# A change to a kernel

A Trainium2 kernel in raw Bass. Each change is traced through the code before it is run; then its result is given, and at the end why.

## The inputs

From the reference program:

~~~python
kernel_name = 'mk_conv_attn_hybrid_d2_conv_nhwc256_r2_672dbb'
~~~

The reference program's inputs, by name, type and shape:

~~~text
x: float32 [4, 32, 32, 128]
L0_conv_v_w: float32 [128, 256]
L0_conv_v_b: float32 [256]
L0_conv_qd_w: float32 [128, 144]
L0_conv_qd_b: float32 [144]
L0_conv_qs_w: float32 [128, 72]
L0_conv_qw_w: float32 [128, 72]
L0_conv_qw_b: float32 [72]
L0_conv_out_w: float32 [256, 128]
L0_conv_out_b: float32 [128]
L0_conv_prior: float32 [1, 1, 1, 1, 9, 2]
L0_conv_dscale: float32 [1, 1, 1, 8, 1, 1]
L1_attn_W_x: float32 [256, 128]
L1_attn_b_x: float32 [256]
L1_attn_W_slice: float32 [32, 32]
L1_attn_b_slice: float32 [32]
L1_attn_W_temp: float32 [1, 32]
L1_attn_b_temp: float32 [1]
L1_attn_W_out: float32 [128, 256]
L1_attn_b_out: float32 [128]
L1_ffn_Wr: float32 [128, 8]
L1_ffn_br: float32 [8]
L1_ffn_ln_g: float32 [8, 128]
L1_ffn_ln_b: float32 [8, 128]
L1_ffn_W1: float32 [8, 128, 512]
L1_ffn_b1: float32 [8, 512]
L1_ffn_W2: float32 [8, 512, 128]
L1_ffn_b2: float32 [8, 128]
~~~

## The kernel

This version passes the check below. Parts that the changes do not touch are left out, as marked.

~~~python
from contextlib import ExitStack
from collections import namedtuple
import concourse.bass as bass
from concourse import mybir
F32 = mybir.dt.float32
I32 = mybir.dt.int32
U32 = mybir.dt.uint32
ALU = mybir.AluOpType
ACT = mybir.ActivationFunctionType
AX = mybir.AxisListType.X
P = 128
B, HH, WW, C = 4, 32, 32, 128
N = HH * WW
NT = N // P
# ... lines 15 to 19 left out
HALF_ROWS = 64
# ... lines 21 to 39 left out
HG, S, DH = 4, 32, 32
LOG_NEG_LOG_EPS = 2.625792
EPS = 1e-5
E, HID = 8, 512
HJ = HID // P
EJ = E * HJ
TOP = 2
# ... lines 47 to 111 left out
xn_ready xt_turned xt_copied router_summed router_chain exp_ready gate_chain gate_done gate_turned
gateT_copied b2_summed b2_added
sort_consts rows_zeroed own_chain ranks_summed rank_chain slots_ready tiles_ready columns_ready rows_sorted
# ... lines 115 to 144 left out
    at = slot - first
    return range(count * at // slots, count * (at + 1) // slots) if 0 <= at < slots else range(0)
def conv_attn_moe(nc, t_in, out):
    x_d = t_in["x"].rearrange("b h w c -> (b h w) c").rearrange("(b t p) c -> b p t c", t=NT, p=P)
    out_d = out.rearrange("b h w c -> (b h w) c").rearrange("(b t p) c -> b p t c", t=NT, p=P)
    with ExitStack() as ctx:
        def sb(name, shape, dt=F32):
            return ctx.enter_context(nc.sbuf_tensor(name, shape, dt))
# ... lines 153 to 158 left out
        sorted_dram = nc.dram_tensor("sorted_rows", [ROWS * P, C], F32, kind="Internal").ap()
        expert_dram = nc.dram_tensor("expert_rows", [ROWS * P, C], F32, kind="Internal").ap()
        values_dram = nc.dram_tensor("group_values", [B, G, N, GC], F32, kind="Internal").ap()
        ident = sb("ident", [P, P])
# ... lines 163 to 165 left out
        wq = sb("wq", [C, COLS])
        wv = sb("wv", [C, G * GC])
# ... lines 168 to 171 left out
        outw = sb("outw", [P, G, C])
        outb_b = sb("outb_b", [P, C])
        boutb_b = sb("boutb_b", [P, C])
# ... lines 175 to 179 left out
        wxT = sb("wxT", [C, 256])
        woutT = sb("woutT", [P, 2, C])
        wt_col = sb("wt_col", [P, 1])
        wc = sb("wc", [C, 2 * P])
        wtc = sb("wtc", [C, 2 * DH])
        wr = sb("wr", [C, E])
        br_b = sb("br_b", [P, E])
        lngT = sb("lngT", [C, E])
# ... lines 188 to 194 stand in the diff
        pos = sb("pos", [P, 2, SET_TILES * K])
        row_i = sb("row_i", [P, 2], I32)
        row_f = sb("row_f", [P, 1])
        pick = sb("pick", [P, NV])
# ... lines 199 to 202 left out
        ones = sb("ones", [P, P])
        earlier = sb("earlier", [P, P])
        before_e = sb("before_e", [P, E, E])
        full_tiles = sb("full_tiles", [P, E])
        x_tok = sb("x_tok", [P, TILES, C])
# ... lines 208 to 215 left out
        at = [0]
        def part(n):
            at[0] += n
            assert at[0] <= REGION, at[0]
            return region[:, at[0] - n:at[0]]
        xwide = part(N + 8)
        xnorm = xwide[:, 0:N]
        xdiff = part(N)
        v_flat = part(NT * G * GC)
        v_sb = v_flat.rearrange("p (t m) -> p t m", t=NT)
        q_flat = part(4 * QN)[0:SETS, :]
        q_all = q_flat.rearrange("p (q g i a k) -> p q g i a k", q=4, g=G, i=NI, a=NA)
        turn_flat = part(G * KINDS * P)
# ... lines 229 to 231 left out
        row_diff = ring_flat[:, G * KINDS * SETS:G * KINDS * SETS + N]
# ... lines 233 to 248 left out
        at[0] = 0
        tn_tok = part(NT * C).rearrange("p (t c) -> p t c", t=NT)
        tnT = part(N)
# ... lines 252 to 255 left out
        woven_slices = slices(part(512), part(512), part(2 * N), part(NT * 256), *(part(2 * P) for _ in range(4)))
        x_flat = xsb[:, :, :, :, :].rearrange("p d s v x -> p (d s v x)")
        y_flat = ysb[:, :, :, :, :].rearrange("p d s u y -> p (d s u y)")
        last_slices = slices(y_flat[:, 0:512], y_flat[:, 512:1024], x_flat[:, 0:2 * N], x_flat[:, 2 * N:4 * N],
                             *(y_flat[:, 1024 + 2 * P * i:1024 + 2 * P * (i + 1)] for i in range(4)))
# ... lines 261 to 267 stand in the diff
        row_marks = part(TOP * NT * E).rearrange("p (c t e) -> p c t e", c=TOP, e=E)
        tile_marks = part(E * E).rearrange("p (i e) -> p i e", e=E)
        owner = part(ROWS * E).rearrange("p (i e) -> p i e", e=E)
        owner_col = part(ROWS * HJ * E).rearrange("p (i j e) -> p i j e", j=HJ, e=E)
        assert at[0] <= REGION - ROWS * C - ROWS * P - 2 * HID
        at[0] = REGION - ROWS * C - ROWS * P - 2 * HID
        xsT = part(ROWS * P).rearrange("p (i n) -> p i n", i=ROWS)
        hT = part(2 * HID).rearrange("p (r j n) -> p r j n", r=2, j=HJ)
        rows_in = region[:, REGION - ROWS * C:REGION].rearrange("p (i c) -> p i c", i=ROWS)
        assert at[0] <= REGION - ROWS * C
        last_rows = x_flat[:, 0:ROWS * C].rearrange("p (i c) -> p i c", i=ROWS)
        last_xsT = x_flat[:, ROWS * C:ROWS * (C + P)].rearrange("p (i n) -> p i n", i=ROWS)
# ... lines 280 to 307 left out
        a_norm = sb("a_norm", [P, 2])
        a_rn = sb("a_rn", [P, 2])
        a_sc = sb("a_sc", [P, 2])
        gate = sb("gate", [P, NT, E])
# ... lines 312 to 317 stand in the diff
        row_no = sb("row_no", [P, 2, TOP * NT], U32)
        reached = sb("reached", [P, ROWS, E + 1])
        owner_f = sb("owner_f", [P, ROWS])
        owner_no = sb("owner_no", [P, 2, ROWS], I32)
# ... lines 322 to 324 left out
        g_w = sb("g_w", [P, 2, TOP, NT])
# ... lines 326 to 330 left out
        g_e = sb("g_e", [P, NT])
        g_den = sb("g_den", [P, NT])
        ps = ctx.enter_context(nc.psum_tensor("ps", [P, 8, 512], F32))
# ... lines 334 to 339 left out
        def pcol(bank, t):
            return ps[:, bank + t // 4, (t % 4) * P:(t % 4 + 1) * P]
# ... lines 342 to 345 left out
        def bank_of(b, use):
            return 6 if b < B - 1 else (4, 2, 0)[use % 3]
# ... lines 348 to 351 left out
        def ring_of(b, i):
            r = i % RING
            return r, b * len(range(r, ROWS, RING)) + i // RING + 1
        def ring_part(b, i, w):
# ... lines 356 to 361 stand in the diff
            return 6 if b else 6 - 2 * h
        def project_bank(ig):
            return 6 if ig < IMAGES_GROUPS - 1 else 4
        def rows_of(ig):
# ... lines 366 to 386 left out
        def _(sp):
            def load(dst, src, which="rest"):
                loads[which] += 1
                sp.dma_start(dst, src).then_inc(s.weights_loaded if which == "rest" else s.conv_weights_loaded, 16)
            def bc(ap, n, rows=P):
                return ap.rearrange("(o n) -> o n", o=1).broadcast_to([rows, n])
            def load_conv_weights():
                nk = G * K
                load(wd_raw, t_in["L0_conv_qd_w"], "conv")
                load(wq[:, 2 * nk:3 * nk], t_in["L0_conv_qs_w"], "conv")
                load(wq[:, 3 * nk:4 * nk], t_in["L0_conv_qw_w"], "conv")
                load(wv[:, :], t_in["L0_conv_v_w"], "conv")
                load(bd_raw, bc(t_in["L0_conv_qd_b"], 2 * nk), "conv")
                load(prior_b[:, :, :].rearrange("p k d -> p (k d)"),
                     bc(t_in["L0_conv_prior"].rearrange("a b c d k x -> (a b c d k x)"), 2 * K), "conv")
                load(dscale_b[:, :], bc(t_in["L0_conv_dscale"].rearrange("a b c g k x -> (a b c g k x)"), G), "conv")
                load(qbias[:, 3 * nk:4 * nk], bc(t_in["L0_conv_qw_b"], nk), "conv")
                load(outb_b[:, :], bc(t_in["L0_conv_out_b"], C), "conv")
                for j in range(4):
                    load(outw[j * GC:(j + 1) * GC, :, :],
                         t_in["L0_conv_out_w"].rearrange("(g c) o -> c g o", g=G), "conv")
                sp.wait_ge(s.constants_made, EARLY_CLEAR)
                load(vbias[0:1, :], bc(t_in["L0_conv_v_b"], G * GC, 1), "conv")
            def load_other_weights():
                load(wx_raw, t_in["L1_attn_W_x"].rearrange("(h p) c -> p h c", p=P))
                load(wout_raw, t_in["L1_attn_W_out"])
                for h in range(HG):
                    load(ws_raw[h * S:(h + 1) * S, :].rearrange("p (j d) -> p j d", j=HG),
                         t_in["L1_attn_W_slice"].rearrange("g (o d) -> g o d", o=1).broadcast_to([S, HG, DH]))
                load(lng, t_in["L1_ffn_ln_g"])
                load(lnb, t_in["L1_ffn_ln_b"])
                load(b1_raw, t_in["L1_ffn_b1"].rearrange("e (j p) -> (e j) p", p=P))
                load(boutb_b[:, :], bc(t_in["L1_attn_b_out"], C))
                load(bx_b[:, :], bc(t_in["L1_attn_b_x"], 256))
                with nc.allow_non_contiguous_dma(reason="bias columns of a few hundred numbers"):
                    load(bx_col[:, :], t_in["L1_attn_b_x"].rearrange("(h p) -> p h", p=P))
                    for h in range(HG):
                        load(bslice_raw[h * S:(h + 1) * S, :], t_in["L1_attn_b_slice"].rearrange("(p o) -> p o", o=1))
                        load(wt_col[h * S:(h + 1) * S, :], t_in["L1_attn_W_temp"].rearrange("o p -> p o"))
# ... lines 426 to 432 stand in the diff
                  .then_inc(s.rows_zeroed, 16)
            def store_values(b):
                sp.wait_ge(s.columns_biased, COLUMN_STEPS * b + 1)
                sp.wait_ge(s.values_copied, (NT - 1) * (b + 1))
# ... lines 437 to 465 left out
            def load_weights(b, i):
# ... lines 467 to 474 left out
                sp.dma_start(ring_part(b, i, 0), t_in["L1_ffn_W1"][bass.ds(e, 1), :, :].rearrange("e d h -> d (e h)"))\
                  .then_inc(ring_loaded[r], 16)
                sp.dma_start(ring_part(b, i, 1).rearrange("p (j d) -> p j d", j=HJ),
                             t_in["L1_ffn_W2"][bass.ds(e, 1), :, :].rearrange("e (j p) d -> p (e j) d", p=P))\
                  .then_inc(ring_loaded[r], 16)
            def load_experts():
                sp.wait_ge(s.out_summed, IMAGES_GROUPS)
                for e in range(E):
                    sp.dma_start(resident[:, e, 0, :], t_in["L1_ffn_W1"][e]).then_inc(s.experts_resident, 16)
                    sp.dma_start(resident[:, e, 1, :].rearrange("p (j d) -> p j d", j=HJ),
                                 t_in["L1_ffn_W2"][e].rearrange("(j p) d -> p j d", p=P))\
# ... lines 486 to 544 left out
        def _(pl):
            pl.memset(ident[:, :], 0.0).then_inc(s.constants_made, 1)
            pl.memset(gn_avg[:, :], 1.0 / GN_GROUP).then_inc(s.constants_made, 1)
            pl.wait_ge(s.constants_made, 2)
            pl.affine_select(out=ident[:, :], in_=ident[:, :], compare_op=ALU.not_equal, fill=1.0, base=0,
# ... lines 550 to 569 left out
            for u in range(NU):
                other = slice((1 - u) * NV * K, (2 - u) * NV * K)
                pl.memset(turn_in[:, :, 2 + u, :, other], 0.0).then_inc(s.constants_made, 1)
            pl.memset(xwide[:, N:N + 8], 0.0).then_inc(s.constants_made, 1)
# ... lines 574 to 579 left out
                    pl.wait_ge(s.constants_made, 18 + q)
                v = head_pick[:, :].rearrange("p (j g) -> p j g", g=S)
                pl.affine_select(out=v, in_=v, compare_op=ALU.not_equal, fill=1.0, base=-32 * q,
                                 pattern=[[-S // HG, HG], [0, S]], channel_multiplier=1).then_inc(s.constants_made, 1)
# ... lines 584 to 589 stand in the diff
            pl.affine_select(out=earlier[:, :], in_=earlier[:, :], compare_op=ALU.is_gt, fill=0.0, base=0,
                             pattern=[[1, P]], channel_multiplier=-1).then_inc(s.sort_consts, 1)
            def sort_rows(b, m):
                c, t = m // NT, m % NT
# ... lines 594 to 617 left out
            def y_distances(ch):
# ... lines 619 to 623 left out
                pl.tensor_tensor(ysb[:, ch % DEPTH, 0:sets, NU - 1, :],
                                 rows_of(ig)[:, 1, first:first + sets].rearrange("p (s o) -> p s o", o=1)
                                 .broadcast_to([P, sets, GRID]),
                                 count[:, :].rearrange("p (o q) -> p o q", o=1).broadcast_to([P, sets, GRID]),
                                 ALU.subtract).then_inc(s.y_away, 1)
            def weigh(ch):
                ig, first, sets = chunk_of(ch)
                pl.wait_ge(s.y_within, ch + 1)
                for u in range(NU):
                    pl.tensor_tensor(ysb[:, ch % DEPTH, 0:sets, u, :], ysb[:, ch % DEPTH, 0:sets, NU - 1, :],
                                     rows_of(ig)[:, 2 + u, first:first + sets].rearrange("p (s o) -> p s o", o=1)
                                     .broadcast_to([P, sets, GRID]), ALU.mult).then_inc(s.y_ready, 1)
# ... lines 636 to 652 left out
        def _(pe):
            later_steps = [later for slot in range(SLOTS) for later in prep_steps(PE_PREP, slot)]
            def prepare(b, step):
# ... lines 656 to 661 left out
                if step == 0:
                    pe.wait_ge(s.x_first_loaded if b == 0 else s.x_rest_loaded, 16 if b == 0 else 16 * (B - 1))
                    for t in range(NT):
                        last = pe.transpose(pcol(6, t), x_tok[:, b * NT + t, :], ident[:, :])
# ... lines 666 to 712 left out
            def turn_weights():
# ... lines 714 to 722 left out
                pe.transpose(ps[:, 7, 2 * P:2 * P + EJ], b1_raw, ident[0:EJ, 0:EJ]).then_inc(s.ffn_turned, 1)
# ... lines 724 to 738 left out
            def products(n):
# ... lines 740 to 743 left out
                for q in range(pairs):
                    for j in range(NJ):
                        col = (before + q) * NJ + j
                        for i in range(NI):
                            rows = slice(HALF_ROWS * i, HALF_ROWS * i + HALF_ROWS)
                            last = pe.matmul(ps[64 * j:64 * j + 64, bank + i, NV * GRID * q:NV * GRID * (q + 1)],
# ... lines 750 to 752 left out
                                             skip_group_check=True)
                last.then_inc(s.a_summed, 1)
            def contract(ig):
# ... lines 756 to 758 left out
                for k in range(xs):
                    for d in range(4):
                        for j in range(4):
                            rows, jc = slice(32 * j, 32 * j + 32), (j + d) % 4
# ... lines 763 to 836 left out
            def attend(b, step):
                woven = b < B - 1
                if step == "turn_tn":
# ... lines 840 to 845 left out
                    for t in range(NT):
                        last = pe.transpose(pcol(bank_of(b, 0), t), tn_tok[:, t, :], ident[:, :])
                    last.then_inc(s.tn_turned, 1)
                elif step == "temps":
                    pe.wait_ge(s.tnT_copied, b + 1)
                    for i in range(4):
                        h, c = i // 2, i % 2
                        last = pe.matmul(ps[32 * i:32 * i + 32, bank_of(b, 3), :], wtc[:, h * DH:(h + 1) * DH],
                                         tnT[:, c * 512:(c + 1) * 512], start=True, stop=True)
                    last.then_inc(s.temps_summed, 1)
                elif step[:-1] == "logits":
# ... lines 857 to 864 left out
                    bank = bank_of(b, 6 + i)
# ... lines 866 to 869 left out
                elif step in ("turn_e0", "turn_e1"):
# ... lines 871 to 877 left out
                    for t in range(NT):
                        last = pe.transpose(pcol(bank_of(b, 10 + h), t), own(b).eT[:, h, t * P:(t + 1) * P], ident[:, :])
                    last.then_inc(s.e_turned, 1)
                elif step == "sums":
                    pe.wait_ge(s.e_copied, 2 * b + 2)
                    for t in range(NT):
                        last = pe.matmul(ps[:, bank_of(b, 12), 0:2 * P], tn_tok[:, t, :], own(b).e_tok[:, t, :],
                                         start=(t == 0), stop=(t == NT - 1))
                    last.then_inc(s.slice_sums, 1)
                elif step == "eid":
                    pe.wait_ge(s.diagonal_made, b + 1)
                    pe.wait_ge(s.sums_copied, b + 1)
                    for h in range(2):
                        both = ps[:, bank_of(b, 12) + 1, h * P:(h + 1) * P]
# ... lines 892 to 894 left out
                elif step == "M":
                    pe.wait_ge(s.bdE_done, b + 1)
                    for h in range(2):
                        last = pe.matmul(ps[:, bank_of(b, 13), h * P:(h + 1) * P], own(b).bdE[:, h, :], woutT[:, h, :],
                                         start=True, stop=True)
                    last.then_inc(s.M_summed, 1)
                elif step == "out":
                    pe.wait_ge(s.M_copied, 2 * b + 2)
                    for t in range(NT):
                        for h in range(2):
                            last = pe.matmul(pcol(bank_of(b, 14), t), own(b).eT[:, h, t * P:(t + 1) * P], own(b).Msb[:, h, :],
                                             start=(h == 0), stop=(h == 1))
                    last.then_inc(s.attn_out, 1)
                elif step == "turn_xt":
                    pe.wait_ge(s.en_chain, 4 * b + 3)
                    pe.wait_ge(s.attn_added, b + 1)
                    for t in range(NT):
                        last = pe.transpose(pcol(bank_of(b, 15), t), tn_tok[:, t, :], ident[:, :])
                    last.then_inc(s.xt_turned, 1)
                elif step == "router":
                    pe.wait_ge(s.xt_copied, b + 1)
                    for t in range(NT):
                        last = pe.matmul(ps[:, bank_of(b, 17), t * E:(t + 1) * E], xtT[:, t * P:(t + 1) * P], wr[:, :],
                                         start=True, stop=True)
                    last.then_inc(s.router_summed, 1)
                elif step == "ranks":
# ... lines 921 to 947 stand in the diff
                pe.wait_ge(s.b2_added, b + 1)
                if q == 0 and b == B - 1:
                    pe.wait_ge(s.hidden_ready, ROWS * b)
                    pe.wait_ge(s.expert_copied, ROWS * b)
                elif q >= 2:
                    pe.wait_ge(s.tiles_scaled, TURNS * b + q - 1)
                for i in range(4 * q, min(4 * q + 4, ROWS)):
                    last = pe.transpose(ps[:, 6 + q % 2, i % 4 * P:(i % 4 + 1) * P], rows_of_tile(b, i), ident[:, :])
# ... lines 956 to 972 left out
            def finish(b, i):
# ... lines 974 to 979 left out
                for j in range(HJ):
                    last = pe.matmul(ps[:, expert_bank(b, i), 0:C], hT[:, i % 2, j, :],
# ... lines 982 to 1047 left out
        def _(act):
            act.wait_ge(s.small_constants, 1)
            def prepare(b, step):
                if step == 0:
                    act.wait_ge(s.x_transposed, b + 1)
                    act.activation(xnorm, two(6), ACT.Copy).then_inc(s.x_copied, 1)
# ... lines 1054 to 1072 left out
                else:
# ... lines 1074 to 1080 left out
                    act.activation(rowstage[:, 2 * h:2 * h + 2, :, :].rearrange("p g r n -> p g (r n)"),
                                   ps[:, bank:bank + 2, 0:KINDS * SETS], ACT.Copy).then_inc(s.rows_copied, 1)
            def turn_weights():
                act.wait_ge(s.weights_turned, 1)
                act.activation(wxT[:, :], ps[:, 6, 0:256], ACT.Copy).then_inc(s.turned_copied, 1)
                act.activation(woutT[:, :, :].rearrange("p h c -> p (h c)"), ps[:, 6, 256:512], ACT.Copy)\
                   .then_inc(s.turned_copied, 1)
                act.wait_ge(s.ffn_turned, 1)
                act.activation(lnbT[:, :], ps[:, 7, P + E:P + 2 * E], ACT.Copy).then_inc(s.ln_cols_copied, 1)
                act.activation(lngT[:, :], ps[:, 7, P:P + E], ACT.Copy).then_inc(s.ln_cols_copied, 1)
                act.activation(ws_bd, ps[:, 7, 0:P], ACT.Copy).then_inc(s.ln_cols_copied, 1)
                act.activation(b1_turned[:, :], ps[:, 7, 2 * P:2 * P + EJ], ACT.Copy).then_inc(s.ln_cols_copied, 1)
            def join_weights():
                act.wait_ge(s.weights_joined, 1)
                act.activation(wc[:, :], ps[:, 6, 0:2 * P], ACT.Copy).then_inc(s.joined_copied, 1)
                act.activation(wtc[:, :], ps[:, 6, 2 * P:2 * P + 2 * DH], ACT.Copy).then_inc(s.joined_copied, 1)
# ... lines 1097 to 1105 left out
            def spread_out(ig):
# ... lines 1107 to 1109 left out
                for m in range(4):
                    j, u = m // 2, m % 2
                    act.activation(osp[:, ig % 2, :, u, :].rearrange("p i (q r) -> p i q r", r=NA)
                                   [:, :, :, NV * j:NV * j + NV],
                                   ps[:, m, 0:NI * AM].rearrange("p (i q v) -> p i q v", i=NI, v=NV),
                                   ACT.Copy).then_inc(s.out_copied, 1)
            def lift(n):
# ... lines 1117 to 1119 left out
                act.activation(asb[:, :, :, first:first + m].rearrange("p x i m -> p i x m"),
                               ps[:, bank:bank + 2, 0:GRID * m].rearrange("p i (m x) -> p i x m", x=GRID),
                               ACT.Copy).then_inc(s.a_lifted, 1)
            def attend(b, step):
# ... lines 1124 to 1126 left out
                elif step == "tnT":
                    act.wait_ge(s.tn_turned, b + 1)
                    act.activation(tnT, two(bank_of(b, 0)), ACT.Copy).then_inc(s.tnT_copied, 1)
                elif step[:-1] == "logits":
# ... lines 1131 to 1135 left out
                    act.activation(own(b).eT[:, h, c * 512:(c + 1) * 512], ps[:, bank_of(b, 6 + i), :], ACT.Identity,
# ... lines 1137 to 1139 left out
                elif step in ("e0", "e1"):
                    h = int(step[-1])
                    act.wait_ge(s.e_turned, 2 * b + h + 1)
                    act.activation(own(b).e_tok[:, :, h * P:(h + 1) * P],
                                   two(bank_of(b, 10 + h)).rearrange("p (t c) -> p t c", t=NT),
                                   ACT.Copy).then_inc(s.e_copied, 1)
                elif step == "sums":
                    act.wait_ge(s.slice_sums, b + 1)
                    act.activation(own(b).sums, ps[:, bank_of(b, 12), 0:2 * P].rearrange("p (h n) -> p h n", h=2),
                                   ACT.Copy).then_inc(s.sums_copied, 1)
                elif step == "M":
                    act.wait_ge(s.M_summed, b + 1)
                    act.wait_ge(s.scale_done, b + 1)
                    for h in range(2):
                        act.activation(own(b).Msb[:, h, :], ps[:, bank_of(b, 13), h * P:(h + 1) * P], ACT.Copy,
# ... lines 1155 to 1161 left out
                elif step == "xt":
                    act.wait_ge(s.xt_turned, b + 1)
                    act.activation(xtT, two(bank_of(b, 15)), ACT.Copy).then_inc(s.xt_copied, 1)
                elif step == "exp":
                    act.wait_ge(s.router_chain, (2 * NT + 2) * (b + 1))
                    act.activation(g_e[:, :], g_d[:, :], ACT.Exp).then_inc(s.exp_ready, 1)
# ... lines 1168 to 1174 stand in the diff
                act.activation(own(b).eT[:, h, :], own(b).eT[:, h, :], ACT.Exp, bias=a_nmax[:, h:h + 1],
                               accum_out=a_sum[:, h:h + 1]).then_inc(s.exp_done, 1)
            def gelu(b, i):
                act.wait_ge(s.hidden_summed, ROWS * b + i + 1)
# ... lines 1179 to 1228 left out
        def _(dve):
            def chain(sem, ins, value):
                ins.then_inc(sem, 1)
                dve.wait_ge(sem, value)
            def along(a, n):
                return a.rearrange("p (m o) -> p m o", o=1).broadcast_to([P, a.shape[1], n])
            def across(a, n):
                return a.rearrange("p (o m) -> p o m", o=1).broadcast_to([P, n, a.shape[1]])
            def small_constants():
# ... lines 1238 to 1250 left out
                dve.tensor_scalar(pos[:, :, :], pos[:, :, :], 1.0, None, ALU.add)
# ... lines 1252 to 1256 left out
                dve.tensor_tensor(pick[:, 1:2], lane[:, 0:1], lane[:, 3:4], ALU.add)
                dve.tensor_tensor(pick[:, 2:3], lane[:, 1:2], past[:, 4:5], ALU.add)
                dve.scalar_tensor_tensor(pick[:, 0:1], lane[:, 2:3], 1.0, past[:, 0:1], ALU.add, ALU.subtract)\
                   .then_inc(s.small_constants, 1)
            def sort_constants():
                dve.wait_ge(s.small_constants, 2)
                dve.tensor_scalar(full_tiles[:, :], count[:, 0:E], float(P), None, ALU.mult)
                dve.tensor_tensor(before_e[:, :, :], along(count[:, 0:E], E), across(count[:, 0:E], E), ALU.is_gt)
            def conv_constants():
# ... lines 1266 to 1269 left out
                for d in range(2):
                    last = dve.tensor_tensor(
                        qbias[:, d * nk:(d + 1) * nk].rearrange("p (g k) -> p g k", g=G),
                        bd_raw.rearrange("p (g k d) -> p d g k", g=G, d=2)[:, d, :, :],
                        prior_b[:, :, d].rearrange("p (o k) -> p o k", o=1).broadcast_to([P, G, K]), ALU.add)
# ... lines 1275 to 1278 left out
            def prepare(b, step):
# ... lines 1280 to 1288 left out
                elif step == 2:
# ... lines 1290 to 1294 left out
                    dve.scalar_tensor_tensor(gn_spread[:, :], gn_diff[:, :], gn_diff[:, :], gn_mv[:, 1:2],
                                             ALU.mult, ALU.add).then_inc(s.spread, 1)
# ... lines 1297 to 1311 left out
                elif step == 16:
                    dve.tensor_tensor(image(b), image(b), outb_b[:, :].rearrange("p (o c) -> p o c", o=1)
                                      .broadcast_to([P, NT, C]), ALU.add).then_inc(s.out_bias_added, 1)
# ... lines 1315 to 1375 left out
            def turn_weights():
# ... lines 1377 to 1379 left out
                dve.tensor_scalar(wt_bd, head_mask[:, :], wt_col[:, :], None, ALU.mult).then_inc(s.setup_done, 1)
            def join_weights():
                dve.wait_ge(s.weights_joined, 1)
                dve.tensor_scalar(bslice_col[:, :], ps[:, 7, 0:2], bslice_raw[:, :], -LOG_NEG_LOG_EPS, ALU.add, ALU.add)
                dve.tensor_tensor(btemp_col[:, :], btemp_col[:, :], ps[:, 7, 2:3], ALU.add).then_inc(s.biases_joined, 1)
# ... lines 1385 to 1395 left out
            def y_ramp(ch, units=None):
# ... lines 1397 to 1401 left out
                else:
                    dve.scalar_tensor_tensor(v, v, 0.0, units.rearrange("p (o q) -> p o q", o=1)
                                             .broadcast_to([P, sets, GRID]), ALU.max, ALU.min).then_inc(s.y_within, 1)
# ... lines 1405 to 1420 left out
            def attend(b, step):
# ... lines 1422 to 1442 left out
                elif step == "bout":
                    dve.wait_ge(s.tile_normalised, b + 1)
                    dve.tensor_tensor(img, img, boutb_b[:, :].rearrange("p (o c) -> p o c", o=1)
                                      .broadcast_to([P, NT, C]), ALU.add).then_inc(s.bout_added, 1)
                elif step == "temps":
                    dve.wait_ge(s.temps_summed, b + 1)
                    chain(s.scale_chain, dve.tensor_scalar(own(b).temp, ps[:, bank_of(b, 3), :], btemp_col[:, :], -0.4,
                                                           ALU.add, ALU.max), 2 * b + 1)
                    chain(s.scale_chain, dve.tensor_scalar(own(b).temp, own(b).temp, 0.4, 0.5, ALU.min, ALU.add), 2 * b + 2)
                elif step == "recip0":
                    dve.reciprocal(own(b).rtemp[:, 0:256], own(b).temp[:, 0:256])
                elif step == "recip1":
                    dve.reciprocal(own(b).rtemp[:, 256:512], own(b).temp[:, 256:512]).then_inc(s.rtemp_ready, 1)
                elif step[:-1] == "logits":
# ... lines 1457 to 1460 left out
                    dve.tensor_tensor(half, half, ps[:, bank_of(b, 6 + i) + 1, :], ALU.mult).then_inc(s.logits_done, 1)
                elif step in ("max0", "max1"):
# ... lines 1463 to 1465 left out
                    dve.tensor_scalar(a_nmax[:, h:h + 1], a_max[:, h:h + 1], -1.0, None, ALU.mult)\
                       .then_inc(s.max_done, 1)
                elif step == "diagonal":
                    dve.wait_ge(s.exp_done, 2 * b + 2)
                    for h in range(2):
                        last = dve.tensor_scalar(own(b).diagonal[:, h, :], ident[:, :], a_sum[:, h:h + 1], None, ALU.mult)
                    last.then_inc(s.diagonal_made, 1)
                elif step == "norms":
                    dve.wait_ge(s.exp_done, 2 * b + 2)
                    chain(s.norm_chain, dve.reciprocal(a_rs[:, :], a_sum[:, :]), 5 * b + 1)
                    chain(s.norm_chain, dve.tensor_tensor(a_norm[:, :], a_sum[:, :], a_rs[:, :], ALU.mult), 5 * b + 2)
                    chain(s.norm_chain, dve.tensor_scalar(a_norm[:, :], a_norm[:, :], 1e-5, None, ALU.add), 5 * b + 3)
                    chain(s.norm_chain, dve.reciprocal(a_rn[:, :], a_norm[:, :]), 5 * b + 4)
                    chain(s.norm_chain, dve.tensor_tensor(a_sc[:, :], a_rs[:, :], a_rn[:, :], ALU.mult), 5 * b + 5)
                    dve.tensor_tensor(a_sc[:, :], a_sc[:, :], a_rs[:, :], ALU.mult).then_inc(s.scale_done, 1)
                elif step == "bdE":
                    dve.wait_ge(s.eid_summed, b + 1)
                    dve.tensor_tensor(own(b).bdE, ps[:, bank_of(b, 12) + 1, 0:256].rearrange("p (h n) -> p h n", h=2),
                                      head_mask[:, :].rearrange("p (o n) -> p o n", o=1).broadcast_to([P, 2, P]),
                                      ALU.mult).then_inc(s.bdE_done, 1)
                elif step == "add":
                    dve.wait_ge(s.attn_out, b + 1)
                    dve.wait_ge(s.bout_added, b + 1)
                    dve.tensor_tensor(img, img, two(bank_of(b, 14)).rearrange("p (t c) -> p t c", t=NT), ALU.add)\
# ... lines 1490 to 1500 left out
                elif step == "normalise1":
                    dve.wait_ge(s.en_std1, b + 1)
                    chain(s.en_chain, dve.reciprocal(norms[:, :, 1], f_sd[:, :]), 4 * b + 2)
                    for t in range(NT):
                        last = dve.tensor_scalar(tn_tok[:, t, :], one(t), norms[:, t, 0:1], norms[:, t, 1:2],
                                                 ALU.subtract, ALU.mult)
# ... lines 1507 to 1517 left out
                elif step == "normalise2":
                    dve.wait_ge(s.en_std2, b + 1)
                    chain(s.en_ready, dve.reciprocal(norms[:, :, 3], f_sd[:, :]), b + 1)
                    for t in range(NT):
                        last = dve.tensor_scalar(xn_tok[:, t, :], tn_tok[:, t, :], norms[:, t, 2:3], norms[:, t, 3:4],
                                                 ALU.subtract, ALU.mult)
# ... lines 1524 to 1528 left out
                elif step == "rows":
# ... lines 1530 to 1532 left out
                elif step == "b2":
                    dve.wait_ge(s.b2_summed, b + 1)
                    dve.tensor_tensor(img, img, two(bank_of(b, 19)).rearrange("p (t c) -> p t c", t=NT), ALU.add)\
                       .then_inc(s.b2_added, 1)
            def find_top(b):
                RC = 2 * NT + 2
                dve.wait_ge(s.router_summed, b + 1)
                chain(s.router_chain, dve.tensor_tensor(
                    rl[:, :, :], ps[:, bank_of(b, 17), 0:NT * E].rearrange("p (t e) -> p t e", e=E),
                    br_b[:, :].rearrange("p (o e) -> p o e", o=1).broadcast_to([P, NT, E]), ALU.add), RC * b + 1)
# ... lines 1543 to 1547 left out
                for t in range(NT):
                    dve.max_index(top_i[:, t, :], top_v[:, t, :], rl[:, t, :]).then_inc(s.router_chain, 1)
                dve.tensor_tensor(g_d[:, :], top_v[:, :, 1], top_v[:, :, 0], ALU.subtract)\
                   .then_inc(s.router_chain, 1)
                dve.wait_ge(s.router_chain, RC * b + 1 + 2 * NT)
# ... lines 1553 to 1571 stand in the diff
                sums = ps[:, bank_of(b, 16), 0:(NT + 1) * E].rearrange("p (t e) -> p t e", e=E)
                dve.wait_ge(s.ranks_summed, b + 1)
                dve.wait_ge(s.sort_consts, 6)
                chain(s.rank_chain, dve.tensor_tensor(tile_marks, along(sums[:, NT, :], E),
                                                      across(full_tiles[:, :], E), ALU.is_gt), RC * b + 1)
                chain(s.rank_chain, dve.tensor_reduce(tile_count[:, :], tile_marks, AX, ALU.add), RC * b + 2)
                chain(s.rank_chain, dve.tensor_tensor(tile_marks, before_e[:, :, :],
                                                      across(tile_count[:, :], E), ALU.mult), RC * b + 3)
                chain(s.rank_chain, dve.tensor_reduce(first_tile[:, :], tile_marks, AX, ALU.add), RC * b + 4)
                chain(s.rank_chain, dve.scalar_tensor_tensor(row_base, across(first_tile[:, :], NT), float(P),
                                                             sums[:, 0:NT, :], ALU.mult, ALU.add), RC * b + 5)
                chain(s.rank_chain, dve.tensor_tensor(
                    row_marks, chosen[:, :, :, :],
                    row_base.rearrange("p (o t) e -> p o t e", o=1).broadcast_to([P, TOP, NT, E]),
                    ALU.mult), RC * b + 6)
                chain(s.rank_chain, dve.tensor_reduce(row_f32[:, :], row_marks
                                                      .rearrange("p c t e -> p (c t) e"), AX, ALU.add), RC * b + 7)
# ... lines 1589 to 1593 left out
                chain(s.rank_chain, dve.tensor_reduce(owner_f[:, :], reached[:, :, 0:E], AX, ALU.add), RC * b + 9)
                dve.tensor_scalar(owner_no[:, b % 2, :], owner_f[:, :], -1.0, None, ALU.add).then_inc(s.tiles_ready, 1)
            def find_columns(b, step):
                CC = 5
                if step == 0:
# ... lines 1599 to 1601 left out
                    chain(s.own_chain, dve.tensor_tensor(one, owner, across(lngT[:, :], ROWS), ALU.mult),
                          CC * b + 2)
                    dve.tensor_reduce(scale_col[:, b % 2, :], one, AX, ALU.add)
                    two_ = owner_col[:, :, 1, :]
                    chain(s.own_chain, dve.tensor_tensor(two_, owner, across(lnbT[:, :], ROWS), ALU.mult),
                          CC * b + 3)
                    chain(s.own_chain, dve.tensor_reduce(shift_col[:, b % 2, :], two_, AX, ALU.add), CC * b + 4)
                elif step == 1:
                    for j in range(HJ):
                        last = dve.tensor_tensor(owner_col[:, :, j, :], owner,
                                                 across(b1_turned[:, :].rearrange("p (e j) -> p e j", j=HJ)[:, :, j],
                                                        ROWS), ALU.mult)
                    chain(s.own_chain, last, CC * b + 5)
                else:
                    dve.tensor_reduce(b1_col[:, b % 2, :, :].rearrange("p i j -> p (i j)"), owner_col
                                      .rearrange("p i j e -> p (i j) e"), AX, ALU.add).then_inc(s.columns_ready, 1)
            def scale_rows(b, q):
# ... lines 1619 to 1621 left out
                for i in range(4 * q, min(4 * q + 4, ROWS)):
                    last = dve.tensor_scalar(turned_rows(b, i), ps[:, 6 + q % 2, i % 4 * P:(i % 4 + 1) * P],
                                             scale_col[:, b % 2, i:i + 1], shift_col[:, b % 2, i:i + 1], ALU.mult, ALU.add)
                last.then_inc(s.tiles_scaled, 1)
            def copy_rows(b, i):
                dve.wait_ge(s.expert_summed, ROWS * b + i + 1)
                dve.tensor_copy(rows_of_tile(b, i), ps[:, expert_bank(b, i), 0:C]).then_inc(s.expert_copied, 1)
# ... lines 1629 to 1637 left out
            def add_rows(b, m):
# ... lines 1639 to 1645 left out
                dve.scalar_tensor_tensor(x1, picked[:, m, :], g_w[:, b % 2, c, t:t + 1], x1, ALU.mult, ALU.add)\
# ... lines 1647 to 1718 left out
~~~

## The check

Each version is built for the chip and then run in the instruction-level simulator with its race detector on. The run must end, and the outputs must be finite and agree with the reference within bounds. A version can fail by a data race, a semaphore race, a deadlock, NaN or inf, wrong values, a read of memory that it has not written, or a refusal by the build. The simulator fills memory that was never written with NaN and refuses most reads of bytes that still belong to an earlier tile.

## Change 1, to the kernel above

~~~diff
--- before.py
+++ after.py
@@ -188,7 +188,7 @@
         lnbT = sb("lnbT", [C, E])
         b1_turned = sb("b1_turned", [P, EJ])
         ring = sb("ring", [P, RING, 2, HID])
-        b2 = sb("b2", [E, C])
+        b2 = sb("b2", [P, C])
         picked = sb("picked", [P, TOP * NT, C])
         eps_col = sb("eps_col", [P, 1])
         width_col = sb("width_col", [P, 1])
@@ -261,7 +261,7 @@
         def own(b):
             return woven_slices if b < B - 1 else last_slices
         at[0] = 0
-        gateT = part(N)[0:E, :]
+        gateT = part(N)[:, 0:NT // 4 * P].rearrange("p (h n) -> p h n", n=P)
         xn_tok = part(NT * C).rearrange("p (t c) -> p t c", t=NT)
         xtT = part(N)
         row_base = part(NT * E).rearrange("p (t e) -> p t e", e=E)
@@ -312,6 +312,8 @@
         gate2 = sb("gate2", [P, NT, E])
         chosen = sb("chosen", [P, TOP, NT, E])
         marks = sb("marks", [P, NT + 1, E])
+        by_two = sb("by_two", [P, NT + 2, E])
+        by_four = sb("by_four", [P, NT + 4, E])
         tile_count = sb("tile_count", [P, E])
         first_tile = sb("first_tile", [P, E])
         row_f32 = sb("row_f32", [P, TOP * NT])
@@ -356,6 +358,9 @@
             return ring[:, i % RING, w, :] if b < B - 1 else tail_ring[i % RING][:, w, :]
         ring_loaded = (s.ring_0, s.ring_1, s.ring_2, s.ring_3)
         tiles_loaded = (s.tiles_loaded_0, s.tiles_loaded_1, s.tiles_loaded_2)
+        def gate_strip(t):
+            j = (2 * t + t // 4) % 4
+            return slice(32 * j, 32 * j + E), t % 4 // 2
         def prep_bank(b, c):
             return 6 if b else 6 - 2 * (c % 2)
         def turn_bank(b, h):
@@ -426,7 +431,8 @@
                 load(btemp_col[:, :], bc(t_in["L1_attn_b_temp"], 1))
                 load(wr[:, :], t_in["L1_ffn_Wr"])
                 load(br_b[:, :], bc(t_in["L1_ffn_br"], E))
-                load(b2[:, :], t_in["L1_ffn_b2"])
+                for j in range(4):
+                    load(b2[32 * j:32 * j + E, :], t_in["L1_ffn_b2"])
                 sp.wait_ge(s.sort_consts, 5)
                 sp.dma_start(sorted_dram.rearrange("(i p) c -> p i c", p=P),
                              zeros[:, :].rearrange("p (o c) -> p o c", o=1).broadcast_to([P, ROWS, C]))\
@@ -584,6 +590,8 @@
             pl.memset(zeros[:, :], 0.0).then_inc(s.sort_consts, 1)
             pl.memset(ones[:, :], 1.0).then_inc(s.sort_consts, 1)
             pl.memset(earlier[:, :], 1.0).then_inc(s.sort_consts, 1)
+            pl.memset(by_two[:, :, :], 0.0)
+            pl.memset(by_four[:, :, :], 0.0)
             pl.memset(marks[:, :, :], 0.0).then_inc(s.sort_consts, 1)
             pl.memset(reached[:, :, :], 0.0).then_inc(s.sort_consts, 1)
             pl.wait_ge(s.sort_consts, 3)
@@ -921,27 +929,24 @@
                     pe.wait_ge(s.gate_done, b + 1)
                     pe.wait_ge(s.sort_consts, 6)
                     bank = bank_of(b, 16)
-                    pe.matmul(ps[:, bank, 0:(NT + 1) * E], earlier[:, :], marks[:, :, :].rearrange("p t e -> p (t e)"),
+                    pe.matmul(ps[:, bank, 0:(NT + 1) * E], ones[:, :], by_two[:, 1:NT + 2, :].rearrange("p t e -> p (t e)"),
                               start=True, stop=False, skip_group_check=True)
-                    for t in range(NT):
-                        last = pe.matmul(ps[:, bank, (t + 1) * E:(NT + 1) * E].rearrange("p (t e) -> p t e", e=E),
-                                         ones[:, :], marks[:, t:t + 1, :].broadcast_to([P, NT - t, E]),
-                                         start=False, stop=(t == NT - 1), skip_group_check=True)
-                    last.then_inc(s.ranks_summed, 1)
+                    pe.matmul(ps[:, bank, 0:NT * E], earlier[:, :], marks[:, 1:NT + 1, :].rearrange("p t e -> p (t e)"),
+                              start=False, stop=True, skip_group_check=True).then_inc(s.ranks_summed, 1)
                 elif step == "turn_gate":
                     if woven:
                         pe.wait_ge(s.slots_ready, b + 1)
                     bank = bank_of(b, 18)
                     for t in range(NT):
-                        last = pe.transpose(ps[0:E, bank + t // 4, (t % 4) * P:(t % 4 + 1) * P], gate[:, t, :],
-                                            ident[:, :])
+                        rows, h = gate_strip(t)
+                        last = pe.matmul(ps[rows, bank, h * P:(h + 1) * P], gate[:, t, :], ident[:, :], start=True, stop=True)
                     last.then_inc(s.gate_turned, 1)
                 elif step == "b2":
                     pe.wait_ge(s.gateT_copied, b + 1)
                     pe.wait_ge(s.slots_ready, b + 1)
-                    for t in range(NT):
-                        last = pe.matmul(pcol(bank_of(b, 19), t), gateT[:, t * P:(t + 1) * P], b2[:, :],
-                                         start=True, stop=True)
+                    for t in (0, 4, 1, 5, 2, 6, 3, 7):
+                        rows, h = gate_strip(t)
+                        last = pe.matmul(pcol(bank_of(b, 19), t), gateT[rows, h, :], b2[rows, :], start=True, stop=True)
                     last.then_inc(s.b2_summed, 1)
             def turn_rows(b, q):
                 pe.wait_ge(tiles_loaded[q // 2], 16 * (b + 1))
@@ -1168,7 +1173,7 @@
                 elif step == "gateT":
                     bank = bank_of(b, 18)
                     act.wait_ge(s.gate_turned, b + 1)
-                    act.activation(gateT, ps[0:E, bank:bank + 2, :].rearrange("p a n -> p (a n)"), ACT.Copy)\
+                    act.activation(gateT, ps[:, bank, 0:NT // 4 * P].rearrange("p (h n) -> p h n", n=P), ACT.Copy)\
                        .then_inc(s.gateT_copied, 1)
             def soften(b, h):
                 act.wait_ge(s.max_done, 2 * b + h + 1)
@@ -1553,19 +1558,25 @@
                 dve.tensor_copy(top_f[:, :, :], top_i[:, :, 0:2])
             def find_gates(b):
                 dve.wait_ge(s.exp_ready, b + 1)
-                chain(s.gate_chain, dve.tensor_scalar(g_den[:, :], g_e[:, :], 1.0, None, ALU.add), 5 * b + 1)
+                chain(s.gate_chain, dve.tensor_scalar(g_den[:, :], g_e[:, :], 1.0, None, ALU.add), 8 * b + 1)
                 if b >= 2:
                     dve.wait_ge(s.rows_added, TOP * NT * (b - 1))
-                chain(s.gate_chain, dve.reciprocal(g_w[:, b % 2, 0, :], g_den[:, :]), 5 * b + 2)
-                chain(s.gate_chain, dve.tensor_tensor(g_w[:, b % 2, 1, :], g_w[:, b % 2, 0, :], g_e[:, :], ALU.mult), 5 * b + 3)
+                chain(s.gate_chain, dve.reciprocal(g_w[:, b % 2, 0, :], g_den[:, :]), 8 * b + 2)
+                chain(s.gate_chain, dve.tensor_tensor(g_w[:, b % 2, 1, :], g_w[:, b % 2, 0, :], g_e[:, :], ALU.mult), 8 * b + 3)
                 for c in range(TOP):
                     last = dve.tensor_tensor(chosen[:, c, :, :], across(count[:, 0:E], NT),
                                              along(top_f[:, :, c], E), ALU.is_equal)
-                chain(s.gate_chain, last, 5 * b + 4)
-                dve.tensor_tensor(marks[:, 0:NT, :], chosen[:, 0, :, :], chosen[:, 1, :, :], ALU.add)
+                chain(s.gate_chain, last, 8 * b + 4)
+                chain(s.gate_chain, dve.tensor_tensor(marks[:, 1:NT + 1, :], chosen[:, 0, :, :], chosen[:, 1, :, :],
+                                                      ALU.add), 8 * b + 5)
+                chain(s.gate_chain, dve.tensor_tensor(by_two[:, 2:NT + 2, :], marks[:, 1:NT + 1, :], marks[:, 0:NT, :],
+                                                      ALU.add), 8 * b + 6)
+                chain(s.gate_chain, dve.tensor_tensor(by_four[:, 4:NT + 4, :], by_two[:, 2:NT + 2, :], by_two[:, 0:NT, :],
+                                                      ALU.add), 8 * b + 7)
+                dve.tensor_tensor(by_two[:, 2:NT + 2, :], by_four[:, 4:NT + 4, :], by_four[:, 0:NT, :], ALU.add)
                 dve.tensor_tensor(gate[:, :, :], chosen[:, 0, :, :], along(g_w[:, b % 2, 0, :], E), ALU.mult)
                 chain(s.gate_chain, dve.tensor_tensor(gate2[:, :, :], chosen[:, 1, :, :], along(g_w[:, b % 2, 1, :], E),
-                                                      ALU.mult), 5 * b + 5)
+                                                      ALU.mult), 8 * b + 8)
                 dve.tensor_tensor(gate[:, :, :], gate[:, :, :], gate2[:, :, :], ALU.add).then_inc(s.gate_done, 1)
             def find_rows(b):
                 RC = 9
~~~

### Trace

1. The hunks, in order.
- `b2` grows from [E, C] to [P, C].
- `gateT` becomes a [128, 2, 128] view of the first 256 columns of the same `part(N)`.
- New SBUF tensors `by_two` [P, 10, 8] and `by_four` [P, 12, 8].
- New helper `gate_strip(t)` returns a partition slice and a column half.
- SP loads `b2` four times, at partitions 0, 32, 64, 96; each load adds 16 to `weights_loaded`.
- Pool adds two memsets without an increment.
- PE: "ranks" becomes two matmuls; "turn_gate" becomes eight matmuls into one bank, `bank_of(b, 18)`; "b2" reads partition strips in the order 0, 4, 1, 5, 2, 6, 3, 7.
- ACT "gateT" copies `ps[:, bank, 0:256]` over all 128 partitions.
- DVE `find_gates`: `gate_chain` goes from 5 to 8 per image; `marks` moves to slots 1..8; a prefix sum runs through `by_two` and `by_four`.

2. Space. `b2` had 512 bytes per partition reserved already. The new tensors add 320 + 384 = 704 bytes per partition. The total cannot be formed from the printed lines.

3. `gate_strip` by hand, j = (2t + t//4) % 4 and h = t % 4 // 2: t=0 gives (0,0), t=1 (2,0), t=2 (0,1), t=3 (2,1), t=4 (1,0), t=5 (3,0), t=6 (1,1), t=7 (3,1). All eight pairs differ, so no two tiles share a strip.

4. The `b2` loads. `load` counts `loads[which] += 1`, so the counter follows the three extra DMAs; the wait that uses it is left out. The four destinations are disjoint. "b2" reads `b2[rows, :]`, partitions 32j..32j+7 only, all loaded.

5. Pool memsets. Is the zeroing ordered before DVE touches the tensors? Both memsets stand before `pl.memset(marks...)`, increment 4, and `reached`, increment 5. The counts of `sort_consts` stay at 6. Each Q7 core writes its own partitions of all three tensors in queue order, so a wait at 4 or more covers the new memsets as it covers `marks`. `find_rows` waits for 6 only after `find_gates`; the wait ahead of the first DVE write to `marks` is among the lines left out. The new tensors stand under whatever covers `marks`.

6. `gate_chain` counts. For b=0 the chains wait for 1 to 8, and there are eight `chain` calls. For b=1 they wait for 9 to 16, for b=3 for 25 to 32. Each value is met by exactly the matching increment.

7. The prefix values. Let m0..m7 be the per-tile marks; `marks[i] = m(i-1)` and `marks[0] = 0`. `by_two[2+i] = m_i + m_(i-1)`. `by_four[4+i] = by_two[2+i] + by_two[i]`, the sum of m_i..m_(i-3), with `by_two[0:2]` zero. The last add gives `by_two[2+i] = by_four[4+i] + by_four[i]`, the sum of m_0..m_i for i up to 7. The zero slots are never rewritten, so later images start clean.

8. Order on DVE. Waits 8b+5, 8b+6 and 8b+7 separate each write from its reader. The unchained rewrite of `by_two[:, 2:NT + 2, :]` follows wait 8b+7, after the read of `by_two` has finished. It precedes the instruction carrying `gate_done`, and the wait at 8b+8 lies between. Next image's rewrite follows `find_rows`, where `dve.wait_ge(s.ranks_summed, b + 1)` covers both matmuls, if the left-out schedule keeps that order.

9. "ranks". The first matmul reads `by_two[:, 1:10, :]`, 72 columns: slot t holds the sum of tiles before t, slot 8 the total. `start=True` writes columns 0..71. The second adds `earlier` times m_t onto columns 0..63 with `start=False`, where the bits are set. This equals the old result, and `sums[:, NT, :]` still holds the total. One increment of `ranks_summed` remains.

10. "turn_gate". `gate[:, t, :]` is [128, 8], so each matmul writes 8 partitions by 128 columns, starting at 0, 32, 64 or 96, a legal column position. All have K=128, one row tile. A second `start=True` in a quadrant clears bits and keeps data, and nothing accumulates. Written after eight trips: partitions 0–7, 32–39, 64–71, 96–103, columns 0..255.

11. ACT "gateT". The old copy read `ps[0:E, ...]`, only what the transposes wrote. The new one reads 128 partitions by 256 columns, and 96 of those partitions are untouched by "turn_gate". Are they unwritten memory? For b<3 the bank is 6; for b=3, 18 % 3 = 0 gives bank 4. Bank 6 was filled on all partitions by the `pcol(6, t)` transposes of `prepare`, and again by "turn_xt". For b=3, `bank_of(3, 15)` is 4, so "turn_xt" fills banks 4 and 5 wholly. `ps` is one tensor for the whole kernel, so the bytes are written under the same name, with finite values. The copy waits for `gate_turned`, which follows all earlier matmuls, since matmuls complete in program order. The stale rows of `gateT` are never read by "b2". The copy writes 256 columns inside the same `part(N)` allotment, whose earlier owner is `tn_tok`; the old copy overwrote its partitions 0–7 at the same point, after the same engine reads.

12. "b2" across row tiles. K is 8 and the operands start at partition 32j, so the matmuls now run on different row tiles, each writing all 128 partitions. The Trainium skill, "PSUM — Partial Sum Buffer", states that different row tiles cannot access one bank at the same time, that software must keep them apart, and that such a clash raises the collision error. The issue order with (row tile, bank offset t//4): t0 (0,0), t4 (1,1), t1 (2,0), t5 (3,1), t2 (0,0), t6 (1,1), t3 (2,0), t7 (3,1). Neighbours alternate banks. But t0 and t1 write the same bank from row tiles 0 and 2, with only t4 between and no wait.

13. Can t0 and t1 overlap? The Trainium skill, "TensorE: Matmul & The Clock Gate", states that matmuls on distinct row groups run concurrently, starting about 4 ns apart, four at once in its measured case. t0, t4, t1, t5 occupy four distinct row groups. t1 can then start about 8 ns after t0, whose 128 columns take over 50 ns. Both write all four quadrants of bank 6 for b=0 (`bank_of(0, 19)`), and t4 with t5 do so on bank 7. Program order of completion does not separate them in time. Before the change every "b2" matmul used row tile 0, so this clash is new. The only waits, `gateT_copied` and `slots_ready`, stand before the loop.

14. Weighing. Counts, values, shapes and the wide PSUM read all close on printed lines. The one fault followed to its end is the unsynchronised pair t0 and t1 on one bank from two row tiles, present in the first image's "b2" step on every schedule. The doubt is whether the one matmul between them counts as separation; no printed line makes it so. The forecast is a PSUM bank conflict reported as a data race.

Verdict before the run: it fails with a data race (chance of passing: 42 in 100).

### Result

The version failed with a data race.

~~~text
PsumBankConflict: PSUM bank conflict (core 0): PE WRITE(ps) and the earlier PE WRITE(ps) both use PSUM bank 6, partitions 0-31, and nothing orders them: the earlier instruction is PE instruction #4138 and engine PE is only synchronized with PE instructions through #4117. PSUM collision: two Tensor Engine matmuls from different row tiles (stationary operands at SBUF partitions 0 and 64, tiling mode 32x128) write the same PSUM bank quadrant (partitions 0-127 and 0-127) without ordering. The PE array runs different row tiles of one tiling mode concurrently; on trn2 this is NRT error 1004 (PSUM_COLLISION) at 4 or more fp32 columns per matmul and silently wrong sums at 1-2 columns.
Prior Instruction I-7704 :  PE Matmult wait:S[slots_ready]>=1 out=[dt.float32@ps_set+3072:[[4096, 128], [1, 128]]] in=[dt.float32@b2_set:[[128, 8], [1, 128]], dt.float32@region_set:[[11680, 8], [1, 128]]] start_tensor_calc=True stop_tensor_calc=True tile_size=(32, 128) tile_position=(0, 0) 
Current Instruction I-7706 :  PE Matmult out=[dt.float32@ps_set+3200:[[4096, 128], [1, 128]]] in=[dt.float32@b2_set+8192:[[128, 8], [1, 128]], dt.float32@region_set+747520:[[11680, 8], [1, 128]]] start_tensor_calc=True stop_tensor_calc=True tile_size=(32, 128) tile_position=(64, 0) 
~~~

## Trying a fix

Steps 12 and 13 found this fault. I-7704 is t=0 at tile_position (0, 0), I-7706 is t=1 at (64, 0); `ps_set+3072` and `+3200` both lie in bank 6. Each output bank needs one row tile, so `gate_strip` must choose j by t // 4.

~~~diff
--- before.py
+++ after.py
@@ -262,5 +262,5 @@
             return woven_slices if b < B - 1 else last_slices
         at[0] = 0
-        gateT = part(N)[:, 0:NT // 4 * P].rearrange("p (h n) -> p h n", n=P)
+        gateT = part(N)[0:64, 0:NT // 2 * P].rearrange("p (h n) -> p h n", n=P)
         xn_tok = part(NT * C).rearrange("p (t c) -> p t c", t=NT)
         xtT = part(N)
@@ -360,6 +360,6 @@
         tiles_loaded = (s.tiles_loaded_0, s.tiles_loaded_1, s.tiles_loaded_2)
         def gate_strip(t):
-            j = (2 * t + t // 4) % 4
-            return slice(32 * j, 32 * j + E), t % 4 // 2
+            j = t // 4
+            return slice(32 * j, 32 * j + E), t % 4
         def prep_bank(b, c):
             return 6 if b else 6 - 2 * (c % 2)
@@ -1174,5 +1174,5 @@
                     bank = bank_of(b, 18)
                     act.wait_ge(s.gate_turned, b + 1)
-                    act.activation(gateT, ps[:, bank, 0:NT // 4 * P].rearrange("p (h n) -> p h n", n=P), ACT.Copy)\
+                    act.activation(gateT, ps[0:64, bank, 0:NT // 2 * P].rearrange("p (h n) -> p h n", n=P), ACT.Copy)\
                        .then_inc(s.gateT_copied, 1)
             def soften(b, h):
~~~

Tiles 0 to 3 use row tile 0 and the first output bank, tiles 4 to 7 row tile 1 and the second, so no bank meets two row tiles. The eight strips stay distinct, fill 512 columns of one bank and fit `part(N)`. No semaphore count or allocation changes. The copy reads stale rows inside two written quadrants, as before. The remaining risk is a second fault in the last image or in left-out lines, which the first stop may hide. Chance of passing: 85 in 100.

The patched version passed the check.

The run confirms that one row tile per output bank ends the conflict, for t4 and t5 too, in the simulator; the patched version was not run on a chip. The patch cures the fault and adds no wait. It gives up two of the four partition strips and the 256-column copy, which is now 512 columns over 64 partitions. The `b2` loads at partitions 64 and 96 now have no reader in "b2" and could go.

## Why change 1 failed

The rule: two matmuls from different row tiles of one tiling mode must not write one bank quadrant without ordering. The message states it, and so does the Trainium skill, "PSUM — Partial Sum Buffer". In the original kernel both operands of every "b2" matmul began at partition 0, so all of them used one row tile and queue order was enough.

A chip would be harmed too: message and page both give error 1004 from 4 fp32 columns, and these matmuls write 128 (not run on a chip).

The trace in hindsight. Steps 12 and 13 decided it: they named the pair, its row tiles, the bank and the first image, and the message bears them out.

The result settles the doubt of step 14: one matmul to another bank in between is no ordering. The clash of t4 and t5 on bank 7 from step 13 is not reported, since the run stopped first; in the patched version both take `j` = 1.

Steps 4, 5 and 8 rested on left-out waits and schedule. The end of step 11 leaned on the old copy's ordering. The patched version keeps the four `b2` loads, the memsets and the prefix sums, which settles those doubts for the simulator only. Its copy reads 64 partitions, so its pass does not test the 128-partition read of step 11 in all images.

To carry over. When a change moves the operands of small-K matmuls to different start partitions, list the row tile and the PSUM bank of every matmul in the loop. Among matmuls of one tiling mode, each bank quadrant must see one row tile unless a wait or an explicit drain orders the writes; alternating banks in issue order does not separate them.
